# A change to a kernel

A Trainium2 kernel in raw Bass. Each change is traced through the code before it is run; then its result is given, and at the end why.

## The inputs

From the reference program:

~~~python
kernel_name = 'mk_decoder_preln_d1_seqx_r2_945b1c'
~~~

The reference program's inputs, by name, type and shape:

~~~text
x: float32 [4, 1024, 512]
ctx_1024: float32 [4, 64, 512]
mask_Bx1xSxS2_ik1: int32 [4, 1, 1024, 64]
L0_attn_W_qkv: float32 [512, 1536]
L0_attn_W_out: float32 [512, 512]
L0_attn_b_out: float32 [512]
L0_xattn_Wq: float32 [512, 512]
L0_xattn_bq: float32 [512]
L0_xattn_Wk: float32 [512, 512]
L0_xattn_bk: float32 [512]
L0_xattn_Wv: float32 [512, 512]
L0_xattn_bv: float32 [512]
L0_xattn_Wo: float32 [512, 512]
L0_ffn_w1: float32 [512, 2048]
L0_ffn_b1: float32 [2048]
L0_ffn_w2: float32 [2048, 512]
L0_ffn_b2: float32 [512]
~~~

## The kernel

This version passes the check below. Parts that the changes do not touch are left out, as marked.

~~~python
import concourse.bass as bass
from concourse import mybir
from contextlib import ExitStack
P = 128
BATCH, SEQ, E = 4, 1024, 512
EC = E // P
TILE = 512
NB = TILE // P
TILES = BATCH * SEQ // TILE
TILES_PER_BATCH = SEQ // TILE
KEYS = 64
HEADS, HEAD_DIM = 16, 32
PAIRS = HEADS // 2
HEADS_PER_CHUNK = P // HEAD_DIM
# ... lines 15 to 22 left out
STAGES = 3
# ... lines 24 to 26 left out
SELF_BANK = (4, 3)
# ... lines 28 to 40 stand in the diff
FIRST_BANK = (0, 1, 5, 3)
def decoder_layer_program(nc, x, ctxT, mask, wqkvT, woutT, b_out, xwqT, bq, xwkT, bk, xwvT, bv, xwoT,
# ... lines 43 to 49 left out
    def f(ap):
        return ap.bitcast(fp32)
    def cols(n, width=P):
        return slice(n * width, (n + 1) * width)
# ... lines 54 to 59 left out
    with whole:
        def names(stack):
            def sb(name, shape, dt=fp32):
                return stack.enter_context(nc.sbuf_tensor(name, shape, dt))
            def pair(name, shape):
                return sb(name + "_hi", shape, fp32r), sb(name + "_lo", shape, fp32r)
            def sem(name):
                return stack.enter_context(nc.semaphore(name))
# ... lines 68 to 70 left out
        sb, pair, sem = names(whole)
        bank = [whole.enter_context(nc.psum_tensor(f"bank{i}", [P, TILE], fp32)) for i in range(8)]
# ... lines 73 to 77 left out
        raws = sb("raws", [P, 2 * STAGES, E])
# ... lines 79 to 97 left out
        z1_ready, z2_ready, z3_ready = ln1[4], ln2[4], ln3[4]
        z1T_done, z1T_hi, z1T_lo = sem("z1T_done"), sem("z1T_hi"), sem("z1T_lo")
        z2T_done, z2T_hi, z2T_lo = sem("z2T_done"), sem("z2T_hi"), sem("z2T_lo")
        z3T_done, z3T_hi, z3T_lo = sem("z3T_done"), sem("z3T_hi"), sem("z3T_lo")
        filled = sem("filled")
        b_loaded = sem("b_loaded")
        proj_done, x2_ready = sem("proj_done"), sem("x2_ready")
# ... lines 105 to 124 left out
        def transposed_rows(pe, ready, t, i, to_bank, done):
            pe.wait_ge(ready, NB * t + i + 1)
            for c in range(EC):
                last = pe.transpose(bank[to_bank][:, cols(c)], zn[:, i, cols(c)], ident[:, :])
            last.then_inc(done, 1)
        def transpose_high(act, i, from_bank, done, made, t):
            act.wait_ge(done, NB * t + i + 1)
            act.activation(zT[0][:, :, cols(i)], chunks(bank[from_bank][:, :]), ACT.Copy).then_inc(made, 1)
        def transpose_low(dve, i, from_bank, hi_made, made, t):
            dve.wait_ge(hi_made, NB * t + i + 1)
            dve.tensor_tensor(zT[1][:, :, cols(i)], chunks(bank[from_bank][:, :]), f(zT[0][:, :, cols(i)]),
                              ALU.subtract).then_inc(made, 1)
        def transposed_chunks(pe, t, first_bank):
            pe.wait_ge(z1_ready, NB * (t + 1))
            for c in range(EC):
                for i in range(NB):
                    last = pe.transpose(bank[first_bank + c][:, cols(i)], zn[:, i, cols(c)], ident[:, :])
# ... lines 142 to 165 left out
        def second_residual(dve, b, i, slot, banks=PROJ_BANK):
            dve.wait_ge(proj_done, NB * b + i + 1)
            dve.tensor_tensor(resid[:, slot, i, :], bank[banks[i]][:, :], resid[:, slot, i, :], ALU.add
                              ).then_inc(x2_ready, 1)
# ... lines 170 to 177 left out
        with layer:
            sb, pair, sem = names(layer)
# ... lines 180 to 185 left out
            x_in = sb("x_in", [P, NB, E])
            bout_row = sb("bout_row", [P, E])
# ... lines 188 to 193 stand in the diff
            bq_col, bk_col = bias_cols[:, 0:EC], bias_cols[:, EC:2 * EC]
            ctx2 = tuple(q[:, :, 0:BATCH * KEYS].rearrange("p c (b k) -> p c b k", b=BATCH) for q in qo)
            wk = attn
# ... lines 197 to 251 left out
            with setup:
                sb, pair, sem = names(setup)
                PARTS = 8
# ... lines 255 to 272 left out
                with nc.Block() as block:
                    @block.sync
                    def _(sp):
# ... lines 276 to 291 left out
                    def _(act):
# ... lines 293 to 316 left out
                    def _(dve):
# ... lines 318 to 344 left out
                        for c in range(EC):
                            chunk_low(dve, 0, c, 4)
                    @block.gpsimd
                    def _(pool):
                        for blocks in (kb_lo[:, 0:EC, :], kb_lo[:, EC:PAIRS, :], *(part_[:, :, :] for part_ in (kb_hi, *vb))):
                            pool.memset(f(blocks), 0.0).then_inc(filled, 1)
                        pool.memset(ident[:, :], 0.0).then_inc(filled, 1)
                        pool.memset(causal[:, :], 0.0).then_inc(filled, 1)
                        pool.memset(minus_half[:, :], -0.5).then_inc(filled, 1)
                        pool.wait_ge(filled, 8)
                        pool.affine_select(out=ident[:, :], in_=ident[:, :], compare_op=ALU.not_equal, fill=1.0,
                                           base=0, pattern=[[-1, P]], channel_multiplier=1).then_inc(shaped, 1)
                        pool.affine_select(out=causal[:, :], in_=causal[:, :], compare_op=ALU.is_ge, fill=MASKED,
                                           base=0, pattern=[[-1, P]], channel_multiplier=1).then_inc(shaped, 1)
# ... lines 359 to 361 left out
                    def _(pe):
                        def fold(first_chunk, banks, done):
                            for c in range(EC):
# ... lines 365 to 370 left out
                                for m in range(EC):
                                    pe.matmul(bank[banks + m][:, :], part[1][:, n % PARTS, cols(m)],
                                              part[0][:, (n + 1) % PARTS, :], start=False, stop=False)
                                    last = pe.matmul(bank[banks + m][:, :], part[0][:, n % PARTS, cols(m)],
# ... lines 375 to 398 left out
            with both:
# ... lines 400 to 405 stand in the diff
                act_in = scratch[:, 0:3, :]
                keysT = raws[:, NB:NB + 2, :].rearrange("p s (b c k) -> p (s b) c k", b=BATCH // 2, c=EC)
                mask_i = sb("mask_i", [P, TILE], i32)
                mask_f = f(mask_i[:, :])
                keys_now = sb("keys_now", [P, EC, KEYS])
                values_now = sb("values_now", [P, E])
                prob = scratch[:, 3, :].rearrange("p (i k) -> p i k", i=NB)
                probT = pair("probT", [P, TILE])
                nmax, nbias = sb("nmax", [P, NB]), sb("nbias", [P, NB])
                sums, den, rden = sb("sums", [P, NB]), sb("den", [P, NB]), sb("rden", [P, NB])
                mask_loaded, mask_ready = sem("mask_loaded"), sem("mask_ready")
# ... lines 417 to 422 stand in the diff
                    sem("s1_large"), sem("s1_masked"), sem("s1_max"), sem("s1_bias"), sem("s1_exp"), sem("s1_den"),
                    sem("s1_rden"), sem("prob_ready"))
                s2_masked, attn_full, attn_lo = sem("s2_masked"), sem("attn_full"), sem("attn_lo")
                keys_done, keys_out, keys_stored = sem("keys_done"), sem("keys_out"), sem("keys_stored")
                kv_loaded, kv_hi, kv_ready = sem("kv_loaded"), sem("kv_hi"), sem("kv_ready")
                x_biased, x1_ready = sem("x_biased"), sem("x1_ready")
                BLOCKS, SECOND = [], []
                for h in range(HEADS_PER_CHUNK):
                    r = cols(h, HEAD_DIM)
                    own, other, low = (
                        part_[cols(at_rows, HEAD_DIM), :, :].rearrange("p (m o) n -> p m o n", o=2)
                        [:, :, h // 2, cols(h % 2, KEYS)]
                        for part_, at_rows in ((kb_hi, h), (kb_hi, (h + 2) % HEADS_PER_CHUNK), (kb_lo, h)))
                    BLOCKS.append(((own, low), keys_now[r, :, :]))
                    SECOND.append((other, keys_now[r, :, :]))
                for h in range(HEADS_PER_CHUNK):
                    r = cols(h % 2, KEYS)
                    BLOCKS.append((
# ... lines 441 to 446 stand in the diff
                def key_chunk(m):
                    return bank[KEY_BANK[m // 2]][:, cols(m % 2, BATCH * KEYS)]
                def pipeline(engine, step, last_step, peeled=0):
# ... lines 450 to 454 left out
                    for t in range(TILES - peeled, TILES):
                        step(t, t - 1, t % 2)
                    last_step(TILES - 1)
                def first(t):
# ... lines 459 to 466 stand in the diff
                    return not (isinstance(a, int) and a >= TILES - 2)
                with nc.Block() as block:
                    @block.sync
                    def _(sp):
# ... lines 471 to 485 left out
                        for n in range(VALUE_PAIRS):
                            sp.wait_ge(values_added, n + 1)
                            for b in (2 * n, 2 * n + 1):
                                for d in range(2):
                                    sp.dma_start(values_dram[b, cols(d, KEYS), :], values[n][cols(b % 2, KEYS), :]
                                                 ).then_inc(values_stored, 16)
# ... lines 492 to 498 stand in the diff
                                if first(a):
                                    sp.wait_ge(values_stored, 32 * BATCH)
                                move_squares(sp, raws, range(QUADS), z1_moved)
# ... lines 502 to 504 left out
                            if b is not None:
                                sp.wait_ge(s2_masked, PAIRS * (b + 1))
# ... lines 507 to 526 left out
                            if b is not None:
                                store_x2(b, 1 - par)
                        def store_x2(b, slot):
                            for i in range(NB):
                                sp.wait_ge(x2_ready, NB * b + i + 1)
                                sp.dma_start(x2_dram[b * NB + i, :, :], resid[:, slot, i, :]
# ... lines 533 to 543 stand in the diff
                                               ALU.subtract).then_inc(attn_lo, 1)
                        def step(a, b, par):
                            if first(a):
                                norm_rstd(pool, mv1, ve1, rstd1, ln1, 1)
# ... lines 548 to 554 stand in the diff
                                pool.wait_ge(x_loaded[i], 16 * (a + 1))
                                pool.tensor_tensor(x_in[:, i, :], x_in[:, i, :], bout_row[:, :], ALU.add
                                                   ).then_inc(x_biased, 1)
# ... lines 558 to 563 stand in the diff
                                for c in range(EC):
# ... lines 565 to 570 stand in the diff
                            norm_rstd(pool, mv3, ve3, rstd3, ln3, 0)
                            for j in range(PAIRS):
# ... lines 573 to 575 left out
                    def _(act):
                        def y_high(a, m):
                            act.wait_ge(y_done, EC * a + m + 1)
                            act.activation(yv[0][:, m, :], bank[y_bank(a, m)][:, :], ACT.Copy).then_inc(y_hi, 1)
                        def v_high(a, i):
                            act.wait_ge(v_done, NB * a + i + 1)
                            act.activation(yv[0][:, i, :], bank[VALUE_BANK[i]][:, :], ACT.Copy).then_inc(v_hi, 1)
# ... lines 583 to 588 stand in the diff
                            act.activation(act_in[:, j % 3, :], act_in[:, j % 3, :], ACT.Silu
# ... lines 590 to 596 stand in the diff
                            for n, r in enumerate(HALVES):
                                act.activation(qo[n][r, m, :], bank[m][r, :], ACT.Identity,
                                               bias=bq_col[r, m:m + 1]).then_inc(q_hi, 1)
                        def weight_high(w, first_chunk, made):
                            for c in range(EC):
                                n = first_chunk + c
                                act.wait_ge(raw_loaded[n % RAWS], 16 * (n // RAWS + 1))
                                act.activation(w[0][:, c, :], raw(n), ACT.Copy).then_inc(made, 1)
                        def z1_high_now(a):
                            act.wait_ge(z1_moved, MOVES * a)
                            act.wait_ge(v_done, NB * a)
                            for c in range(EC):
                                z1_high(c)
                        def z1_high(c):
                            act.activation(by_blocks(zT[0], c), by_quads(c), ACT.Copy).then_inc(z1T_hi, 1)
                        def step(a, b, par):
# ... lines 613 to 640 left out
                            act.activation(probT[0][:, :], bank[PROB_BANK][:, :], ACT.Copy).then_inc(pT_hi, 1)
                            if b is not None:
                                silu(b, 6)
# ... lines 644 to 651 stand in the diff
                                for m in range(EC):
                                    if m % 2 == 0:
                                        act.wait_ge(keys_done, m // 2 + 1)
                                    act.activation(keysT[:, :, m, :], key_chunk(m).rearrange(
# ... lines 656 to 663 stand in the diff
                                y_high(a + 1, 0)
                                y_high(a + 1, 1)
                                if first(a):
                                    for i in range(NB):
                                        act.wait_ge(z2T_done, i + 1)
                                        act.activation(attn[0][:, :, cols(i)], chunks(bank[FIRST_Z2_BANK[i]][:, :]),
                                                       ACT.Copy).then_inc(z2T_hi, 1)
                                else:
                                    act.wait_ge(z2_moved, MOVES * a)
                                    for c in range(EC):
                                        act.activation(by_blocks(attn[0], c), by_quads(c), ACT.Copy
                                                       ).then_inc(z2T_hi, 1)
                                y_high(a + 1, 2)
# ... lines 677 to 683 stand in the diff
                                q_high(b, m)
# ... lines 685 to 707 left out
                    def _(dve):
# ... lines 709 to 716 left out
                        def queries_low(chunks_):
                            for c in chunks_:
                                dve.wait_ge(wq_hi, c + 1)
                                dve.tensor_tensor(wq[1][:, c, :], raw(WQ_CHUNK + c), f(wq[0][:, c, :]),
                                                  ALU.subtract).then_inc(wq_lo, 1)
                        def add_values():
                            dve.wait_ge(bias_loaded, 64)
                            for b in range(VALUE_PAIRS):
                                dve.wait_ge(values_done, b + 1)
                                dve.tensor_tensor(values[b], bank[b][:, :], bv_row[:, :], ALU.add
# ... lines 727 to 732 stand in the diff
                                dve.scalar_tensor_tensor(qo[n][HALVES[1 - n], m, :], bank[m][r, :],
                                                         bq_col[r, m:m + 1], f(qo[n][r, m, :]), ALU.add,
                                                         ALU.subtract).then_inc(q_lo, 1)
                        def mask_scores(b, j, banks=SCORE_BANK):
                            dve.wait_ge(s2_done, PAIRS * b + j + 1)
                            if j >= 3:
                                dve.wait_ge(attn_lo, PAIRS * b + j - 2)
                            dve.scalar_tensor_tensor(act_in[:, j % 3, :], bank[banks[j]][:, :], CROSS_SCALE,
                                                     mask_f[:, :], ALU.mult, ALU.mult).then_inc(s2_masked, 1)
# ... lines 742 to 748 stand in the diff
                            dve.wait_ge(z1T_hi, EC * a + c + 1)
                            dve.tensor_tensor(by_blocks(zT[1], c), by_quads(c), f(by_blocks(zT[0], c)), ALU.subtract
                                              ).then_inc(z1T_lo, 1)
                        def rows_ahead(n, b):
                            if b is not None and first(b):
                                dve.wait_ge(z2T_done, NB)
# ... lines 755 to 757 left out
                        def turn2(a, b):
                            dve.wait_ge(z2_ready, NB * (a + 1))
                            dve.wait_ge(attn_lo, PAIRS * (b + 1))
# ... lines 761 to 764 left out
                        def z2_low(a, c):
                            dve.wait_ge(z2T_hi, EC * a + c + 1)
                            dve.tensor_tensor(by_blocks(attn[1], c), by_quads(c), f(by_blocks(attn[0], c)), ALU.subtract
                                              ).then_inc(z2T_lo, 1)
                        def turn(a, blocks):
                            if more(a):
                                for i in blocks:
                                    dve.transpose(turned[:, :, i, :], zn[:, i, :].rearrange(
                                        "p (b f) -> p b f", f=SQUARE)).then_inc(z1_turned, 1)
                        def mask_now(b):
                            dve.wait_ge(mask_loaded, 32 * (b + 1))
# ... lines 776 to 782 stand in the diff
                            if b is not None:
                                if more(a):
# ... lines 785 to 859 left out
                            for i in range(NB):
# ... lines 861 to 863 left out
                                dve.tensor_tensor(x1_rows(i, par), bank[BLOCK_BANK[i]][:, :], x_in[:, i, :],
                                                  ALU.add).then_inc(x1_ready, 1)
# ... lines 866 to 868 left out
                            dve.wait_ge(x1_ready, NB * (a + 1))
# ... lines 870 to 876 stand in the diff
                            for i in range(NB):
                                dve.bn_aggr(mv2[:, i, :], stats[:, i, :]).then_inc(ln2[1], 1)
                            if more(a):
# ... lines 880 to 894 left out
                                if first(a):
                                    for i in range(NB):
                                        dve.wait_ge(z2T_hi, i + 1)
                                        dve.tensor_tensor(attn[1][:, :, cols(i)],
                                                          chunks(bank[FIRST_Z2_BANK[i]][:, :]),
                                                          f(attn[0][:, :, cols(i)]), ALU.subtract).then_inc(z2T_lo, 1)
# ... lines 901 to 905 left out
                            else:
# ... lines 907 to 924 stand in the diff
                            mask_scores(b, 0, LAST_SCORE_BANK)
# ... lines 926 to 946 left out
                    def _(pe):
                        def project(to_bank, lhs, rhs, done):
                            for c in range(EC):
                                last = product(pe, bank[to_bank][:, :], lhs(c), rhs(c), c == 0, c == EC - 1)
# ... lines 951 to 962 left out
                        def cross_output(b, m, banks=OUT_BANK):
                            pe.wait_ge(attn_lo, PAIRS * b + 2 * m + 2)
                            for n in range(2):
                                j = 2 * m + n
# ... lines 967 to 972 stand in the diff
                            if c == EC - 1:
                                last.then_inc(proj_done, 1)
                        def query_share(source, m, c):
                            last = product(pe, bank[m][:, :], at(wq, c, cols(m)), at(source, c), c == 0, c == EC - 1)
                            if c == EC - 1:
                                last.then_inc(q_done, 1)
                        def queries(b):
                            if first(b):
                                pe.wait_ge(wq_lo, EC)
                                pe.wait_ge(z2T_lo, NB)
                            for m, c in [(m, 0) for m in range(EC)] + [(m, c) for m in range(EC)
                                                                       for c in range(1, EC)]:
# ... lines 985 to 1000 stand in the diff
                            if b is not None:
                                queries(b)
# ... lines 1003 to 1009 stand in the diff
                            if b is None:
# ... lines 1011 to 1014 left out
                            pe.wait_ge(y_lo, EC * (a + 1))
                            if b is not None:
                                pe.wait_ge(s2_masked, PAIRS * b + 1)
# ... lines 1018 to 1020 left out
                            for i in range(NB):
                                for c in range(EC):
                                    pe.matmul(self_scores(i, slice(None)), yv[0][:, c, cols(i)],
                                              zT_parts[:, :, c, cols(i)], start=c == 0, stop=False)
                                    last = pe.matmul(self_scores(i, 1), yv[1][:, c, cols(i)],
                                                     zT[0][:, c, cols(i)], start=False, stop=c == EC - 1)
                                if i % 2 == 1:
                                    last.then_inc(s1_done, 1)
                            if b is not None:
# ... lines 1030 to 1036 stand in the diff
                                cross_scores(2)
# ... lines 1038 to 1043 left out
                            for i in range(NB):
                                last = pe.transpose(bank[PROB_BANK][:, cols(i)], prob[:, i, :], ident[:, :])
# ... lines 1046 to 1052 stand in the diff
                            pe.wait_ge(pT_lo, a + 1)
                            if b is not None:
                                pe.wait_ge(s2_masked, PAIRS * (b + 1))
                            for i in range(NB):
                                pe.wait_ge(v_lo, NB * a + max(i, 1) + 1)
# ... lines 1058 to 1072 stand in the diff
                                    for c in range(EC):
                                        last = product(pe, key_chunk(m), at(wk, c, cols(m)),
                                                       at(ctx2, c), c == 0, c == EC - 1)
                                    if m % 2 == 1:
                                        last.then_inc(keys_done, 1)
                            if more(a):
                                pe.wait_ge(x1_ready, NB * (a + 1))
                                pe.wait_ge(z1T_lo, EC * (a + 2))
                                for m in range(EC):
                                    y_rows(a + 1, m)
                                    if first(a) and m == 1:
                                        pe.wait_ge(keys_out, EC)
                                        for i in range(NB):
# ... lines 1086 to 1101 stand in the diff
                                transposed_rows(pe, z3_ready, 0, i, FIRST_BANK[i], z3T_done)
# ... lines 1103 to 1109 stand in the diff
                            cross_scores(3, LAST_SCORE_BANK)
                            transposed_rows(pe, z3_ready, 0, 2, FIRST_BANK[2], z3T_done)
# ... lines 1112 to 1129 stand in the diff
        feed = ExitStack()
        with feed:
            sb, pair, sem = names(feed)
# ... lines 1133 to 1152 left out
            with nc.Block() as block:
                @block.sync
                def _(sp):
# ... lines 1156 to 1185 left out
                def _(pool):
# ... lines 1187 to 1216 left out
                def _(act):
# ... lines 1218 to 1237 left out
                def _(dve):
# ... lines 1239 to 1276 left out
                def _(pe):
# ... lines 1278 to 1311 left out
def kernel(x, ctx_1024, mask_Bx1xSxS2_ik1, L0_attn_W_qkv, L0_attn_W_out, L0_attn_b_out, L0_xattn_Wq, L0_xattn_bq,
# ... lines 1313 to 1330 left out
    for name, value in laid_out.items():
        a = np.ascontiguousarray(value)
        arrays[f"in_{name}"] = a
        args.append(nc.dram_tensor(f"in_{name}", a.shape, mybir.dt.from_np(a.dtype), kind="ExternalInput").ap())
    args.append(nc.dram_tensor("out_dram", (BATCH, SEQ, E), mybir.dt.float32, kind="ExternalOutput").ap())
# ... lines 1336 to 1338 left out
~~~

## The check

Each version is built for the chip and then run in the instruction-level simulator with its race detector on. The run must end, and the outputs must be finite and agree with the reference within bounds. A version can fail by a data race, a semaphore race, a deadlock, NaN or inf, wrong values, a read of memory that it has not written, or a refusal by the build. The simulator fills memory that was never written with NaN and refuses most reads of bytes that still belong to an earlier tile.

## Change 1, to the kernel above

~~~diff
--- before.py
+++ after.py
@@ -28,13 +28,14 @@
 PROB_BANK = 0
 KEY_BANK = (7, 5)
 SCORE_BANK = (4, 5, 6, 7, 1, 2, 3, 4)
-OUT_BANK = (7, 5, 1, 0)
+OUT_BANK = (7, 5)
+WIDE_BANK = ((7, 5), (1, 0))
 BLOCK_BANK = (2, 3, 4, 6)
-FIRST_Z2_BANK = (7, 5, 0, 1)
-Y_BANK = (2, 3, 4, 6)
+FIRST_Z2_BANK = (2, 3, 4, 6)
+LAST_Z2_BANK = (7, 5, 1, 0)
+Y_BANK = (0, 1, 7, 5)
 FIRST_Y_BANK = (4, 6, 5, 7)
-PROJ_BANK = (7, 5, 1, 0)
-END_PROJ_BANK = (7, 0, 1, 5)
+PROJ_BANK = (2, 3, 4, 6)
 LAST_SCORE_BANK = (6, 7, 4, 5, 2, 6, 3, 4)
 LAST_OUT_BANK = (7, 6, 4, 6)
 LAST_PROJ_BANK = (0, 1, 2, 7)
@@ -188,6 +189,7 @@
             causal = sb("causal", [P, P])
             kb_hi, kb_lo = pair("kb", [P, PAIRS, P])
             vb = pair("vb", [P, PAIRS, P])
+            o_rest = raws[:, NB:NB + 2, :]
             qo = pair("qo", [P, EC, TILE])
             attn = pair("attn", [P, 4, TILE])
             bias_cols = sb("bias_cols", [P, LINE])
@@ -400,6 +402,7 @@
                 sb, pair, sem = names(both)
                 yv = pair("yv", [P, EC, TILE])
                 scratch = sb("scratch", [P, NB, E])
+                vb_wide = sb("vb_wide", [P, NB, P], fp32r)
                 turned2 = scratch[:, :, :].rearrange("p n e -> p (n e)").rearrange(
                     "p (c q i t) -> p (c q) i t", c=EC, q=QUADS, i=NB)
                 HALVES = cols(0, P // 2), cols(1, P // 2)
@@ -417,6 +420,7 @@
                 y_done, s1_done, v_done, pT_done, pv_done = (
                     sem("y_done"), sem("s1_done"), sem("v_done"), sem("pT_done"), sem("pv_done"))
                 q_done, s2_done, o_done = sem("q_done"), sem("s2_done"), sem("o_done")
+                o_rested, o_summed, o_wide_lo = sem("o_rested"), sem("o_summed"), sem("o_wide_lo")
                 y_hi, v_hi, pT_hi, q_hi, o_hi = sem("y_hi"), sem("v_hi"), sem("pT_hi"), sem("q_hi"), sem("o_hi")
                 y_lo, v_lo, pT_lo, q_lo, o_lo = sem("y_lo"), sem("v_lo"), sem("pT_lo"), sem("q_lo"), sem("o_lo")
                 s1_large, s1_masked, s1_max, s1_bias, s1_exp, s1_den, s1_rden, prob_ready = (
@@ -441,6 +445,19 @@
                         tuple(v[r, :, :].rearrange("p (m o) n -> p m o n", o=2)[:, :, h // 2, cols(h, HEAD_DIM)]
                               for v in vb),
                         values_now[r, :].rearrange("p (m h e) -> p m h e", m=EC, e=HEAD_DIM)[:, :, h, :]))
+                NARROW, WIDE = [], []
+                for h in range(HEADS_PER_CHUNK):
+                    r = cols(h % 2, KEYS)
+                    source = values_now[r, :].rearrange("p (m h e) -> p m h e", m=EC, e=HEAD_DIM)[:, :, h, :]
+                    hi, lo = (v[r, :, :].rearrange("p (m o) n -> p m o n", o=2)[:, :, h // 2, cols(h, HEAD_DIM)]
+                              for v in vb)
+                    NARROW.append((hi[:, 0:2, :], lo[:, 0:2, :], source[:, 0:2, :]))
+                    hi, lo = (vb_wide[r, :, :].rearrange("p (m o) n -> p m o n", o=2)
+                              [:, :, h // 2, cols(at_cols, HEAD_DIM)]
+                              for at_cols in (h, (h + 2) % HEADS_PER_CHUNK))
+                    WIDE.append((hi, lo, source[:, 2:EC, :]))
+                KV_HI = len(SECOND + BLOCKS + WIDE)
+                KV_LO = HEADS_PER_CHUNK + len(NARROW + WIDE)
                 def self_scores(i, part_):
                     return bank[SELF_BANK[i // 2]][:, :].rearrange(
                         "p (i s n) -> p i s n", i=2, s=2)[:, i % 2, part_, :]
@@ -459,8 +476,6 @@
                     return isinstance(t, int) and t == 0
                 def y_bank(a, m):
                     return FIRST_Y_BANK[m] if first(a) else Y_BANK[m]
-                def proj_bank(a):
-                    return PROJ_BANK if more(a) else END_PROJ_BANK
                 def more(a):
                     return not (isinstance(a, int) and a == TILES - 1)
                 def twice_more(a):
@@ -492,7 +507,7 @@
                         sp.dma_start(b2_row[:, :], b2.partition_broadcast(P)).then_inc(b_loaded, 16)
                         def step(a, b, par):
                             if b is not None:
-                                sp.wait_ge(kv_ready, len(BLOCKS) * (b + 1))
+                                sp.wait_ge(kv_ready, KV_LO * (b + 1))
                                 load_kv(b + 1)
                             if more(a):
                                 sp.wait_ge(z1_turned, NB * (a + 1))
@@ -533,11 +548,16 @@
                                              ).then_inc(x2_stored[i], 16)
                         def last_step(b):
                             sp.wait_ge(z2_moved, MOVES * (TILES - 2))
+                            sp.wait_ge(o_wide_lo, 2 * (TILES - 1))
                             for c in range(STAGES):
                                 load_ff_weights(sp, c)
                         pipeline(sp, step, last_step, peeled=2)
                     @block.gpsimd
                     def _(pool):
+                        def wide_low(b, m):
+                            pool.wait_ge(o_hi, EC * b + m + 1)
+                            pool.tensor_tensor(qo[1][:, m, :], o_rest[:, m - 2, :], f(qo[0][:, m, :]), ALU.subtract
+                                               ).then_inc(o_wide_lo, 1)
                         def silu_low(b, j):
                             pool.wait_ge(attn_full, PAIRS * b + j + 1)
                             pool.tensor_tensor(attn[1][:, j % 4, :], act_in[:, j % 3, :], f(attn[0][:, j % 4, :]),
@@ -548,7 +568,7 @@
                             if more(a):
                                 pool.wait_ge(z1_ready, NB * (a + 2))
                                 if b is not None:
-                                    pool.wait_ge(kv_ready, len(BLOCKS) * b + HEADS_PER_CHUNK)
+                                    pool.wait_ge(kv_ready, KV_LO * b + HEADS_PER_CHUNK)
                             else:
                                 pool.wait_ge(z2_ready, NB * a)
                             for i in range(NB):
@@ -558,6 +578,7 @@
                             if b is not None:
                                 for j in range(8):
                                     silu_low(b, j)
+                                wide_low(b, 2)
                             else:
                                 pool.wait_ge(prob_ready, NB)
                                 pool.wait_ge(wo_hi, EC)
@@ -565,6 +586,8 @@
                                     pool.tensor_tensor(wo[1][:, c, :], raw(WO_CHUNK + c), f(wo[0][:, c, :]),
                                                        ALU.subtract).then_inc(wo_lo, 1)
                             norm_rstd(pool, mv2, ve2, rstd2, ln2, a)
+                            if b is not None:
+                                wide_low(b, 3)
                             if twice_more(a):
                                 norm_rstd(pool, mv1, ve1, rstd1, ln1, a + 2)
                         def last_step(b):
@@ -583,6 +606,14 @@
                         def o_high(b, m, banks=OUT_BANK):
                             act.wait_ge(o_done, EC * b + m + 1)
                             act.activation(qo[0][:, m, :], bank[banks[m]][:, :], ACT.Copy).then_inc(o_hi, 1)
+                        def wide_rest(b, m):
+                            act.wait_ge(o_done, EC * b + m + 1)
+                            for n, r in enumerate(HALVES):
+                                act.activation(o_rest[r, m - 2, :], bank[WIDE_BANK[m - 2][n]][HALVES[1 - n], :], ACT.Copy
+                                               ).then_inc(o_rested, 1)
+                        def wide_high(b, m):
+                            act.wait_ge(o_summed, 4 * b + 2 * m - 2)
+                            act.activation(qo[0][:, m, :], o_rest[:, m - 2, :], ACT.Copy).then_inc(o_hi, 1)
                         def silu(b, j):
                             act.wait_ge(s2_masked, PAIRS * b + j + 1)
                             act.activation(attn[0][:, j % 4, :], act_in[:, j % 3, :], ACT.Silu)
@@ -590,7 +621,8 @@
                                            ).then_inc(attn_full, 1)
                         def keys_high(b):
                             act.wait_ge(kv_loaded, 32 * (b + 1))
-                            for hi, source in SECOND + [(hi, source) for (hi, _), source in BLOCKS]:
+                            for hi, source in (SECOND + [(hi, source) for (hi, _), source in BLOCKS]
+                                               + [(hi, source) for hi, _, source in WIDE]):
                                 act.activation(hi, source, ACT.Copy).then_inc(kv_hi, 1)
                         def q_high(b, m):
                             act.wait_ge(q_done, EC * b + m + 1)
@@ -644,8 +676,12 @@
                                 v_high(a, 2)
                                 v_high(a, 3)
                                 silu(b, 7)
-                                o_high(b, 2)
-                                o_high(b, 3)
+                                wide_rest(b, 2)
+                                wide_rest(b, 3)
+                                if more(a):
+                                    z1_high_now(a + 1)
+                                wide_high(b, 2)
+                                wide_high(b, 3)
                             else:
                                 v_high(a, 3)
                                 z1_high_now(a + 1)
@@ -656,8 +692,6 @@
                                         "p (b k) -> p b k", b=BATCH), ACT.Identity, bias=bk_col[:, m:m + 1]
                                         ).then_inc(keys_out, 1)
                             if more(a):
-                                if b is not None:
-                                    z1_high_now(a + 1)
                                 if not first(a):
                                     act.wait_ge(z2_turned, NB * a)
                                     move_squares(act, scratch, range(QUADS // 2, QUADS), z2_moved)
@@ -677,7 +711,7 @@
                                 y_high(a + 1, 3)
                             else:
                                 for i in range(NB):
-                                    transpose_high(act, i, BLOCK_BANK[i], z2T_done, z2T_hi, 1)
+                                    transpose_high(act, i, LAST_Z2_BANK[i], z2T_done, z2T_hi, 1)
                         def last_step(b):
                             keys_high(b)
                             for m in range(3):
@@ -727,6 +761,11 @@
                                                   ).then_inc(values_added, 1)
                         def o_low(b, m, banks=OUT_BANK):
                             low(qo, m, banks[m], o_hi, o_lo, EC * b + m + 1)
+                        def wide_sum(b, m):
+                            for n, r in enumerate(HALVES):
+                                dve.wait_ge(o_rested, 4 * b + 2 * (m - 2) + n + 1)
+                                dve.tensor_tensor(o_rest[r, m - 2, :], bank[WIDE_BANK[m - 2][n]][r, :], o_rest[r, m - 2, :],
+                                                  ALU.add).then_inc(o_summed, 1)
                         def q_low(b, m):
                             for n, r in enumerate(HALVES):
                                 dve.wait_ge(q_hi, 2 * (EC * b + m) + n + 1)
@@ -742,7 +781,7 @@
                         def x1_rows(i, par):
                             return resid[:, par, i, :]
                         def start_step(b):
-                            dve.wait_ge(kv_hi, len(SECOND + BLOCKS) * b + len(SECOND) + HEADS_PER_CHUNK)
+                            dve.wait_ge(kv_hi, KV_HI * b + len(SECOND) + HEADS_PER_CHUNK)
                             for (hi, lo), source in BLOCKS[:HEADS_PER_CHUNK]:
                                 dve.tensor_tensor(lo, source, f(hi), ALU.subtract).then_inc(kv_ready, 1)
                         def z1_low(a, c):
@@ -776,7 +815,11 @@
                             dve.tensor_scalar(mask_f[:, :], mask_i[:, :], 0.0, None, ALU.not_equal
                                               ).then_inc(mask_ready, 1)
                         def values_low(b):
-                            dve.wait_ge(kv_hi, len(SECOND + BLOCKS) * (b + 1))
+                            dve.wait_ge(kv_hi, KV_HI * (b + 1))
+                            for hi, lo, source in NARROW + WIDE:
+                                dve.tensor_tensor(lo, source, f(hi), ALU.subtract).then_inc(kv_ready, 1)
+                        def last_values_low(b):
+                            dve.wait_ge(kv_hi, KV_HI * (b + 1))
                             for (hi, lo), source in BLOCKS[HEADS_PER_CHUNK:]:
                                 dve.tensor_tensor(lo, source, f(hi), ALU.subtract).then_inc(kv_ready, 1)
                         def step(a, b, par):
@@ -870,7 +913,7 @@
                             dve.nop(nofuse=True)
                             for i in range(NB):
                                 if b is not None and i in (1, 2):
-                                    o_low(b, i + 1)
+                                    wide_sum(b, i + 1)
                                 dve.bn_stats(stats[:, i, :], x1_rows(i, par)).then_inc(ln2[0], 1)
                             dve.wait_ge(ln2[0], NB * (a + 1))
                             dve.nop(nofuse=True)
@@ -907,18 +950,18 @@
                                 next_stats(dve, TILES, (0, 1))
                                 norm_rows(dve, lambda i: x1_rows(i, par), mv2, rstd2, ln2, a)
                                 for i in range(3):
-                                    second_residual(dve, b, i, 1 - par, END_PROJ_BANK)
+                                    second_residual(dve, b, i, 1 - par)
                                 for i in range(NB):
-                                    transpose_low(dve, i, BLOCK_BANK[i], z2T_hi, z2T_lo, a)
+                                    transpose_low(dve, i, LAST_Z2_BANK[i], z2T_hi, z2T_lo, a)
                                 next_stats(dve, TILES, (2, 3))
-                                second_residual(dve, b, 3, 1 - par, END_PROJ_BANK)
+                                second_residual(dve, b, 3, 1 - par)
                         def last_step(b):
                             aggregate(dve, TILES, mv3, ln3)
                             start_step(b)
                             dve.wait_ge(z2T_done, 2 * NB)
                             norm_rows(dve, lambda i: x_in[:, i, :], mv3, rstd3, ln3, 0)
                             q_low(b, 0)
-                            values_low(b)
+                            last_values_low(b)
                             q_low(b, 1)
                             mask_now(b)
                             dve.wait_ge(mask_ready, b + 1)
@@ -967,6 +1010,15 @@
                                 last = product(pe, bank[banks[m]][:, :], at(vb, j), at(attn, j % 4),
                                                n == 0, n == 1)
                             last.then_inc(o_done, 1)
+                        def wide_output(b, m):
+                            pe.wait_ge(attn_lo, PAIRS * b + 2 * m + 2)
+                            for n in range(2):
+                                j = 2 * m + n
+                                to = bank[WIDE_BANK[m - 2][n]][:, :]
+                                pe.matmul(to, vb_wide[:, j - NB, :], attn[1][:, j % 4, :], start=True, stop=False)
+                                last = pe.matmul(to, vb_wide[:, j - NB, :], attn[0][:, j % 4, :],
+                                                 start=False, stop=True)
+                            last.then_inc(o_done, 1)
                         def output_share(i, c, banks):
                             last = product(pe, bank[banks[i]][:, :], at(qo, c, cols(i)), at(wo, c),
                                            c == 0, c == EC - 1)
@@ -985,16 +1037,16 @@
                                 if m == 0 and not first(b):
                                     pe.wait_ge(z2T_lo, EC * b + c + 1)
                                 if c == 0:
-                                    if m >= 2:
-                                        pe.wait_ge(y_lo, EC * (b + 1) + m - 1)
+                                    if m < 2:
+                                        pe.wait_ge(y_lo, EC * (b + 1) + m + 1)
                                     elif not first(b):
-                                        pe.wait_ge(x2_ready, NB * b - m)
+                                        pe.wait_ge(x2_ready, NB * b - 5 + m)
                                 query_share(attn, m, c)
                         def last_queries(b, chunks_):
                             pe.wait_ge(z2T_lo, NB * (b + 1))
                             for m in chunks_:
-                                if m < 2:
-                                    pe.wait_ge(x2_ready, NB * b - 2 + m)
+                                if m >= 2:
+                                    pe.wait_ge(x2_ready, NB * b - 5 + m)
                                 for c in range(EC):
                                     query_share(zT, m, c)
                         def step(a, b, par):
@@ -1003,7 +1055,7 @@
                                 if not first(b):
                                     pe.wait_ge(x2_ready, NB * b)
                                 pe.wait_ge(y_lo, EC * (a + 1))
-                                pe.wait_ge(kv_ready, len(BLOCKS) * b + HEADS_PER_CHUNK)
+                                pe.wait_ge(kv_ready, KV_LO * b + HEADS_PER_CHUNK)
                                 for m in range(2):
                                     pe.wait_ge(q_lo, 2 * (EC * b + m + 1))
                                     cross_scores(m)
@@ -1030,7 +1082,7 @@
                                 pe.wait_ge(s2_masked, PAIRS * b + 3)
                             value_rows(1)
                             if b is not None:
-                                pe.wait_ge(kv_ready, len(BLOCKS) * (b + 1))
+                                pe.wait_ge(kv_ready, KV_LO * (b + 1))
                                 pe.wait_ge(s2_masked, PAIRS * b + 4)
                                 cross_output(b, 0)
                                 cross_output(b, 1)
@@ -1046,7 +1098,7 @@
                             last.then_inc(pT_done, 1)
                             if b is not None:
                                 for i in (2, 3):
-                                    pe.wait_ge(o_lo, EC * b + i - 1)
+                                    pe.wait_ge(o_lo, 2 * b + i - 1)
                                     value_rows(i)
                             else:
                                 value_rows(3)
@@ -1058,15 +1110,19 @@
                                 product(pe, bank[BLOCK_BANK[i]][:, :], at(probT, cols(i)), at(yv, i), True, True
                                         ).then_inc(pv_done, 1)
                             if b is not None:
-                                cross_output(b, 2)
-                                cross_output(b, 3)
+                                wide_output(b, 2)
+                                wide_output(b, 3)
                                 if first(b):
                                     pe.wait_ge(wo_lo, EC)
-                                for i in range(NB if more(a) else 3):
-                                    for c in range(EC):
-                                        if i == 0:
-                                            pe.wait_ge(o_lo, EC * b + c + 1)
-                                        output_share(i, c, proj_bank(a))
+                                for c in range(EC):
+                                    if c < 2:
+                                        pe.wait_ge(o_lo, 2 * b + c + 1)
+                                    else:
+                                        pe.wait_ge(o_wide_lo, 2 * b + c - 1)
+                                    for i in range(NB if more(a) else 3):
+                                        if c == 0:
+                                            pe.wait_ge(x1_ready, NB * a + i + 1)
+                                        output_share(i, c, PROJ_BANK)
                             else:
                                 pe.wait_ge(wk_lo, EC)
                                 for m in range(EC):
@@ -1086,16 +1142,17 @@
                                             transposed_rows(pe, z2_ready, a, i, FIRST_Z2_BANK[i], z2T_done)
                             else:
                                 for i in range(NB):
-                                    transposed_rows(pe, z2_ready, a, i, BLOCK_BANK[i], z2T_done)
+                                    transposed_rows(pe, z2_ready, a, i, LAST_Z2_BANK[i], z2T_done)
+                                pe.wait_ge(x1_ready, NB * (a + 1))
                                 for c in range(EC):
-                                    output_share(3, c, END_PROJ_BANK)
+                                    output_share(3, c, PROJ_BANK)
                         def last_step(b):
                             last_queries(b, range(3))
-                            pe.wait_ge(kv_ready, len(BLOCKS) * b + HEADS_PER_CHUNK)
+                            pe.wait_ge(kv_ready, KV_LO * b + HEADS_PER_CHUNK)
+                            pe.wait_ge(x2_ready, NB * b)
                             pe.wait_ge(q_lo, 2 * (EC * b + 1))
                             cross_scores(0, LAST_SCORE_BANK)
                             last_queries(b, [3])
-                            pe.wait_ge(x2_ready, NB * b)
                             pe.wait_ge(q_lo, 2 * (EC * b + 2))
                             cross_scores(1, LAST_SCORE_BANK)
                             for i in range(2):
@@ -1103,7 +1160,7 @@
                             pe.wait_ge(q_lo, 2 * (EC * b + 3))
                             pe.wait_ge(s2_masked, PAIRS * b + 2)
                             cross_scores(2, LAST_SCORE_BANK)
-                            pe.wait_ge(kv_ready, len(BLOCKS) * (b + 1))
+                            pe.wait_ge(kv_ready, KV_LO * b + len(BLOCKS))
                             cross_output(b, 0, LAST_OUT_BANK)
                             pe.wait_ge(q_lo, 2 * (EC * b + 4))
                             pe.wait_ge(s2_masked, PAIRS * b + 4)
@@ -1112,18 +1169,18 @@
                             pe.wait_ge(s2_masked, PAIRS * b + 6)
                             cross_output(b, 1, LAST_OUT_BANK)
                             pe.wait_ge(z3T_lo, 2)
-                            pe.wait_ge(o_lo, EC * b + 1)
+                            pe.wait_ge(o_lo, 2 * b + 1)
                             for i in range(NB):
                                 output_share(i, 0, LAST_PROJ_BANK)
                             pe.wait_ge(s2_masked, PAIRS * (b + 1))
-                            pe.wait_ge(o_lo, EC * b + 2)
+                            pe.wait_ge(o_lo, 2 * b + 2)
                             for i in range(NB):
                                 output_share(i, 1, LAST_PROJ_BANK)
                             cross_output(b, 2, LAST_OUT_BANK)
                             cross_output(b, 3, LAST_OUT_BANK)
                             transposed_rows(pe, z3_ready, 0, 3, FIRST_BANK[3], z3T_done)
                             for c in (2, 3):
-                                pe.wait_ge(o_lo, EC * b + c + 1)
+                                pe.wait_ge(o_lo, 2 * b + c + 1)
                                 for i in range(NB):
                                     output_share(i, c, LAST_PROJ_BANK)
                         pipeline(pe, step, last_step, peeled=2)
~~~

### Trace

1. The hunks in order.
- Banks: `OUT_BANK` (7,5); new `WIDE_BANK` ((7,5),(1,0)) and `LAST_Z2_BANK` (7,5,1,0); `FIRST_Z2_BANK` and `PROJ_BANK` (2,3,4,6); `Y_BANK` (0,1,7,5); `END_PROJ_BANK` and `proj_bank` removed.
- `o_rest` aliases `raws[:, 4:6, :]`.
- `vb_wide`, [128,4,128] fp32r, 2048 bytes a partition.
- Semaphores `o_rested`, `o_summed`, `o_wide_lo`.
- `NARROW`, `WIDE`, 4 entries each; `KV_HI` = 4+8+4 = 16; `KV_LO` = 4+8 = 12.
- SP: `kv_ready` rescaled; last step waits on `o_wide_lo`.
- Pool: `wide_low` writes `qo[1]` chunks 2, 3.
- ACT: `wide_rest`, `wide_high`; `keys_high` also writes the `WIDE` hi blocks; `z1_high_now` moved.
- DVE: `wide_sum` replaces `o_low` 2, 3; `values_low` over `NARROW + WIDE`; `last_values_low`.
- PE: `wide_output` reads `vb_wide`; query, projection and `o_lo` waits re-indexed.

2. Which bytes of `vb_wide` are written? The view is `vb_wide[r]` as (m, o), index j' = 2m+o, with o = h//2 and rows r = `cols(h % 2, KEYS)`. Hi goes to column block h, lo to block (h+2)%4, each 32 wide.
- h=0: rows 0-63, o=0, hi columns 0-31, lo columns 64-95.
- h=1: rows 64-127, o=0, hi 32-63, lo 96-127.
- h=2: rows 0-63, o=1, hi 64-95, lo 0-31.
- h=3: rows 64-127, o=1, hi 96-127, lo 32-63.

For every j', rows 0-63 receive columns 0-31 and 64-95 only, and rows 64-127 receive columns 32-63 and 96-127 only. Half of each 128×128 block, 1024 of the 2048 bytes a partition, has no writer in `keys_high` or `values_low`.

3. Which bytes are read? `pe.matmul(to, vb_wide[:, j - NB, :], attn[1][:, j % 4, :], start=True, stop=False)`. For m=2, j = 4, 5 gives j' = 0, 1. For m=3, j = 6, 7 gives j' = 2, 3. Each read covers all 128 partitions and all 128 columns as the stationary operand. The layout is block-diagonal, so the off-blocks must hold zero for the two heads of a pair to stay apart.

4. Who zeroes the off-blocks? The printed setup loop is `for blocks in (kb_lo[:, 0:EC, :], kb_lo[:, EC:PAIRS, :], *(part_[:, :, :] for part_ in (kb_hi, *vb)))` with `pool.memset(f(blocks), 0.0)`. That is 5 memsets, plus `ident`, `causal` and `minus_half`, which makes 8 and matches `wait_ge(filled, 8)`. The diff has no hunk in that block. `vb_wide` is allocated in `both`, after `setup` closes, so the setup block cannot name it. The name is new, so lines left out of the old version cannot contain it. In the diff it appears at three places only: the allocation, the `WIDE` views and `wide_output`. No line writes the off-blocks.

5. What do those bytes hold? `vb_wide` follows `yv` (2 × 8 KiB) and `scratch` (8 KiB) in the `both` stack, in space freed when `setup` closes. The setup allocations are left out, apart from `PARTS = 8`, so their extent is not printed. Two cases follow. The bytes may belong to a setup tensor, and then the simulator refuses the read. Or they were never written, and then the read is of unwritten, NaN-filled memory. In both cases the matmul reads memory this tensor has not written. The first such read is `wide_output(0, 2)` on PE in step a=1, b=0, and it happens on every schedule that gets that far.

6. Can a deadlock come first through the `kv` counts? ACT raises `kv_hi` 16 times per `keys_high`. `start_step(b)` waits for 16b+8, which is SECOND plus four key blocks. `values_low` waits for 16(b+1). `kv_ready` gains 4+8 = 12 per b, so PE's waits at b=0 (4, then 12) and at b=3 (40, 48) are met exactly. In the last step b=7, `start_step` and `last_values_low` bring 84 to 92, and PE waits for `KV_LO * b + len(BLOCKS)` = 92. SP has no wait for 96 in its last step. All of these close.

7. The `o` counts. `o_lo` now gains 2 per b in steps. `low` still waits on `o_hi` at 4b+m+1, and `o_hi` gains 2 from `o_high` plus 2 from `wide_high`. PE waits 2b+1 and 2b+2. In the last step four `o_low` calls take 14 to 18, and PE waits 15, 16, 17, 18. `o_rested` gains 4 per b, and `wide_sum(b, 2)` waits 4b+1, 4b+2, `wide_sum(b, 3)` waits 4b+3, 4b+4. `wide_high` waits `o_summed` at 4b+2 and 4b+4. `o_wide_lo` reaches 14 after b=6, the value SP awaits. `wide_low` waits `o_hi` at 4b+3 and 4b+4. The counts agree on the first, middle and last trips.

8. Races in step a=0, before the read of step 5? The banks that change there are `FIRST_Z2_BANK` (2,3,4,6) and `y_bank(1, m)` = (0,1,7,5).
- Banks 2,3,4,6 are read by DVE for `x1_rows`. PE waits `x1_ready` at 4 before `y_rows`, and the transposes follow it.
- `y_rows(1, 2)` writes bank 7 and `y_rows(1, 3)` writes bank 5, which are `KEY_BANK`. `pe.wait_ge(keys_out, EC)` at m == 1 precedes both.
- Bank 0 held the probabilities, read by ACT and DVE. `pe.wait_ge(pT_lo, a + 1)` precedes the write.
- Bank 1's earlier users are partly in left-out lines.

In `queries(0)`, banks 0 and 1 wait `y_lo` at 5 and 6, the reads of y chunks 0 and 1 of tile 1. Banks 2 and 3 wait `z2T_lo` at 4. No printed conflict results.

9. Does `o_rest` collide with `keysT`, the same `raws[:, 4:6, :]`? ACT writes `keysT` in step 0, and SP stores it. The first `o_rest` write follows `o_done` at 3, hence `kv_ready` at 12 and `kv_loaded`. The `keys_stored` wait in SP is left out. This write comes after `wide_output(0, 2)` in any case, so it cannot precede step 5. `move_squares(sp, raws, ...)` and `raw(n)` index slots by left-out code.

10. Legality of the new operands. `wide_rest` reads PSUM partitions 64-127 and writes SBUF partitions 0-63 on ACT. `wide_sum` has one PSUM input and one SBUF input on the same half, within the one-PSUM-input limit stated in the Trainium skill, page "PSUM — Partial Sum Buffer". `wide_low` on GpSimd touches SBUF only, with both inputs at partition 0. On the partition shift in the ACT copy, the Trainium skill does not say. In `values_low` the `WIDE` subtract reads `source` and `hi` on the same rows r. The 2 KiB growth cannot be added to a total, since many allocations are left out, so a space refusal stays possible but unshown.

11. Later banks. `wide_output` writes 7, 5, 1, 0 after PE has waited `o_lo` at 2b+2, `s2_masked` at 8(b+1) and `pT_lo`. ACT and DVE reads of each wide bank are separated by `o_rested`, and they fall on opposite halves. These accesses come at or after the read of step 5.

12. Weighing. The unwritten half of `vb_wide` is certain on every schedule and is read at the first `wide_output`, in step a=1. A build refusal over space or the shifted copy would come earlier, but no printed line shows one. The semaphore counts hold, and no earlier race appears in the printed lines. The forecast is a refused read of unwritten or stale memory. NaN in the output is the second reading, if the fill value were simply multiplied through.

Verdict before the run: it reads memory that it has not written, or goes out of bounds (chance of passing: 3 in 100).

### Result

The version read memory that it had not written, or went out of bounds.

~~~text
RuntimeError: Attempt to read data for sbuf tensor vb_wide (id: 44) accessed memory that's potentially conflicting with
  - part_lo (line 64, 
~~~

## Trying a fix

Steps 2 to 5 found this fault. The refused tensor is `vb_wide`, and `part_lo`, where the message is cut, is the older tensor whose bytes it still meets. A repair must zero the off-blocks before `keys_high(0)`, inside `both`, so `setup` needs no additional space.

~~~diff
--- before.py
+++ after.py
@@ -422,4 +422,5 @@
                 q_done, s2_done, o_done = sem("q_done"), sem("s2_done"), sem("o_done")
                 o_rested, o_summed, o_wide_lo = sem("o_rested"), sem("o_summed"), sem("o_wide_lo")
+                wide_filled = sem("wide_filled")
                 y_hi, v_hi, pT_hi, q_hi, o_hi = sem("y_hi"), sem("v_hi"), sem("pT_hi"), sem("q_hi"), sem("o_hi")
                 y_lo, v_lo, pT_lo, q_lo, o_lo = sem("y_lo"), sem("v_lo"), sem("pT_lo"), sem("q_lo"), sem("o_lo")
@@ -555,4 +556,5 @@
                     @block.gpsimd
                     def _(pool):
+                        pool.memset(f(vb_wide[:, :, :]), 0.0).then_inc(wide_filled, 1)
                         def wide_low(b, m):
                             pool.wait_ge(o_hi, EC * b + m + 1)
@@ -621,4 +623,5 @@
                                            ).then_inc(attn_full, 1)
                         def keys_high(b):
+                            act.wait_ge(wide_filled, 1)
                             act.wait_ge(kv_loaded, 32 * (b + 1))
                             for hi, source in (SECOND + [(hi, source) for (hi, _), source in BLOCKS]
~~~

The memset covers every byte of `vb_wide`. ACT waits for it before its first hi block, DVE follows through `kv_hi`, and PE through `kv_ready`, so all writes and reads are ordered after the zeros. Later trips rewrite only the diagonal blocks. The new semaphore disturbs no count. The remaining risk is a fault that the refused read hid, such as the moved `z1_high_now` or the reuse of `raws` by `o_rest`; the printed waits seem to order both. Chance of passing: 83 in 100.

The patched version passed the check.

The run confirms that the zeros cure the fault; the patched version was not run on a chip. The change stays whole, for one memset and a wait that later trips find met. "must zero the off-blocks" "inside `both`" is too strong: allocated beside `vb`, the tensor could join the setup memset. "before `keys_high(0)`" is too strong as well for the off-blocks alone: zeros written only there need to be ordered before the first `wide_output`. The memset of the patch covers the whole tensor, so it does need that earlier order. "only the diagonal blocks" omits the lo blocks at `(h + 2) % HEADS_PER_CHUNK`. The order claimed for `raws` partly rests on left-out lines.

## Why change 1 failed

The deciding rule comes from the check: most reads, this matmul's included, are refused while any of their bytes still belong to an earlier tensor, even if other bytes of the operand have been written. Before the change all cross outputs read `vb`, which the setup memset zeroes whole before its blocks are filled. A chip would be harmed too (not run): the matmul contracts over all 128 rows, so any nonzero leftover in those blocks enters the outputs.

The trace in hindsight. Steps 2 to 5 decided it, and they hold. The message settles step 5's two cases: the bytes belonged to an earlier tensor.

The runs settle step 10's doubts for the build: neither the shifted ACT copy nor the space was refused. The patched version keeps both, and keeps the `o_rest` and `keysT` alias, which settles nothing about the chip. Steps 5, 8 and 9 rested partly on left-out lines (setup allocations, bank 1's earlier users, the `keys_stored` wait), as did step 10's space remark. The trace named no second fault, and the patched version showed none.

To carry over. When a change adds a block-structured matmul operand that is written through sliced views and read whole, map the written blocks against the read and find the line that zeroes the rest under the new name. Check also that the zeroing stands in a scope that can reach the tensor, and that it is ordered before the first read; zeroing that also covers the blocks must be ordered before the first block is written.
